# A change to a kernel

A Trainium2 kernel in raw Bass for eight cores. Each change is traced through the code before it is run; then its result is given, and at the end why.

## The inputs

From the reference program:

~~~python
kernel_name = 'mk_seq_preln_d1_jaxref_1024_644334'
def setup_inputs(seed: int = 0):
    np.random.seed(seed)
    _w = jnp.asarray
    def _L0_attn_setup():
        import jax, jax.numpy as jnp
        import numpy as np
        B, S, D = (4, 4096, 1024)
        key = jax.random.key(seed)
        ks = jax.random.split(key, 7)
        scale = 1.0 / np.sqrt(D)
        return {'x': jax.random.normal(ks[0], (B, S, D), dtype=jnp.float32), 'Wk': jax.random.normal(ks[1], (D, D), dtype=jnp.float32) * scale, 'bk': jax.random.normal(ks[2], (D,), dtype=jnp.float32) * scale, 'Wv': jax.random.normal(ks[3], (D, D), dtype=jnp.float32) * scale, 'bv': jax.random.normal(ks[4], (D,), dtype=jnp.float32) * scale, 'Wq': jax.random.normal(ks[5], (D, D), dtype=jnp.float32) * scale, 'bq': jax.random.normal(ks[6], (D,), dtype=jnp.float32) * scale}
    _L0_attn_in = _L0_attn_setup()
    def _L0_ffn_setup():
        import jax, jax.numpy as jnp
        import numpy as np
        MODEL_DIM = 1024
        HIDDEN = 2048
        NUM_GROUPS = 2
        EXPERTS_PER_GP = 4
        NUM_EXPERTS = NUM_GROUPS * EXPERTS_PER_GP
        TOP_K = 2
        B, T = (2, 2048)
        def _swiglu(x):
            a, b = jnp.split(x, 2, axis=-1)
            return jax.nn.silu(a) * b
        key = jax.random.key(seed)
        ks = jax.random.split(key, 7)
        s = 0.02
        return {'x': jax.random.normal(ks[0], (B, T, MODEL_DIM), jnp.float32), 'w_in': jax.random.normal(ks[1], (HIDDEN * 2, MODEL_DIM), jnp.float32) * s, 'w_out': jax.random.normal(ks[2], (MODEL_DIM, HIDDEN), jnp.float32) * s, 'w1': jax.random.normal(ks[3], (HIDDEN * 2, MODEL_DIM), jnp.float32) * s, 'w2': jax.random.normal(ks[4], (NUM_EXPERTS, MODEL_DIM, HIDDEN), jnp.float32) * s, 'wg': jax.random.normal(ks[5], (NUM_GROUPS, MODEL_DIM), jnp.float32) * s, 'we': jax.random.normal(ks[6], (NUM_EXPERTS, MODEL_DIM), jnp.float32) * s, 'gb': jnp.zeros((NUM_GROUPS,), jnp.float32), 'eb': jnp.zeros((NUM_EXPERTS,), jnp.float32)}
    _L0_ffn_in = _L0_ffn_setup()
    _d = {
        "L0_attn_x": _L0_attn_in["x"],
        "L0_attn_Wk": _L0_attn_in["Wk"],
        "L0_attn_bk": _L0_attn_in["bk"],
        "L0_attn_Wv": _L0_attn_in["Wv"],
        "L0_attn_bv": _L0_attn_in["bv"],
        "L0_attn_Wq": _L0_attn_in["Wq"],
        "L0_attn_bq": _L0_attn_in["bq"],
        "L0_ffn_w_in": _L0_ffn_in["w_in"],
        "L0_ffn_w_out": _L0_ffn_in["w_out"],
        "L0_ffn_w1": _L0_ffn_in["w1"],
        "L0_ffn_w2": _L0_ffn_in["w2"],
        "L0_ffn_wg": _L0_ffn_in["wg"],
        "L0_ffn_we": _L0_ffn_in["we"],
        "L0_ffn_gb": _L0_ffn_in["gb"],
        "L0_ffn_eb": _L0_ffn_in["eb"],
    }
    _x0 = _d["L0_attn_x"]
    _d["L0_attn_x"] = jax.random.normal(jax.random.fold_in(jax.random.key(seed), 1), (4, 8192, 1024), dtype=_x0.dtype)
    del _x0
    return _d
~~~

## The kernel

This version passes the check below. Parts that the changes do not touch are left out, as marked.

~~~python
import math
from collections import deque
from contextlib import ExitStack
import numpy as np
import ml_dtypes
import concourse.bass as bass
import concourse.mybir as mybir
from concourse.bass_utils import run_bass_kernel_spmd
F32 = mybir.dt.float32
BF16 = mybir.dt.bfloat16
I32 = mybir.dt.int32
ALU = mybir.AluOpType
ACTF = mybir.ActivationFunctionType
AX = mybir.AxisListType
BF = ml_dtypes.bfloat16
D = 1024
HID = 2048
NE = 8
NCORES = 8
BIG = 1e30
SB0 = 16640
C0 = 1.0 / 32.0
CLASSES = ((0, 1), (0, 2), (0, 3), (1, 3), (1, 2), (2, 3),
           (4, 5), (4, 6), (4, 7), (5, 7), (5, 6), (6, 7))
def _chunkmaj(a, p=128):
    R, C = a.shape
    return np.ascontiguousarray(
        a.reshape(R // p, p, C).transpose(1, 0, 2).reshape(p, (R // p) * C)
    )
def _make_consts():
    N = D
# ... lines 32 to 57 left out
def _pieces_16(w):
    a = w.reshape(16, 128, 8, 128)
    return np.ascontiguousarray(a.transpose(0, 3, 2, 1).reshape(16, 128, 1024))
def build_nc(T=4096, TP=4096):
    assert T == 4096 and TP == 4096
    NT = T // 128
    NPT = TP // 128
    nc = bass.Bass("TRN2", target_bir_lowering=False)
    x_d = nc.dram_tensor("x", [T, D], F32, kind="ExternalInput")
    xp_d = nc.dram_tensor("xp", [TP, D], F32, kind="ExternalInput")
    mask_d = nc.dram_tensor("mask", [128, 1], F32, kind="ExternalInput")
    wk_d = nc.dram_tensor("Wk", [128, 8 * D], F32, kind="ExternalInput")
    wv_d = nc.dram_tensor("Wv", [128, 8 * D], F32, kind="ExternalInput")
    wq_d = nc.dram_tensor("Wq", [128, 8 * D], F32, kind="ExternalInput")
    bk_d = nc.dram_tensor("bk", [128, 8], F32, kind="ExternalInput")
    bv_d = nc.dram_tensor("bv", [128, 8], F32, kind="ExternalInput")
    bq_d = nc.dram_tensor("bq", [128, 8], F32, kind="ExternalInput")
    ft_d = nc.dram_tensor("ft", [128, 4 * D], BF16, kind="ExternalInput")
    gm_d = nc.dram_tensor("gmat", [128, 8 * 512], BF16, kind="ExternalInput")
    id_d = nc.dram_tensor("ident", [128, 128], F32, kind="ExternalInput")
    lt_d = nc.dram_tensor("ltri", [128, 128], F32, kind="ExternalInput")
    wia_d = nc.dram_tensor("w_inT_a", [16, 128, D], F32, kind="ExternalInput")
    wib_d = nc.dram_tensor("w_inT_b", [16, 128, D], F32, kind="ExternalInput")
    w1a_d = nc.dram_tensor("w1T_a", [16, 128, D], F32, kind="ExternalInput")
    w1b_d = nc.dram_tensor("w1T_b", [16, 128, D], F32, kind="ExternalInput")
    wo_d = nc.dram_tensor("w_outT", [128, 16 * D], F32, kind="ExternalInput")
    w2_d = nc.dram_tensor("w2T", [NE, 128, 16 * D], F32, kind="ExternalInput")
    wg_d = nc.dram_tensor("wgT", [128, 80], F32, kind="ExternalInput")
    gb_d = nc.dram_tensor("gbeb", [128, 10], F32, kind="ExternalInput")
    out_d = nc.dram_tensor("out", [T, D], F32, kind="ExternalOutput")
    x1s_d = nc.dram_tensor("x1s", [T, D], F32)
    hi_d = nc.dram_tensor("hi_s", [T, D], BF16)
    hs_d = nc.dram_tensor("hs_s", [NT, 128, 16, 128], BF16)
    y0_d = nc.dram_tensor("y0_s", [T, D], F32)
    rec_d = nc.dram_tensor("rec_s", [T, 16], F32)
    PE, DVE, ACT, SP, PL = nc.tensor, nc.vector, nc.scalar, nc.sync, nc.gpsimd
    with ExitStack() as glob:
        sem = lambda name: glob.enter_context(nc.semaphore(name))
        def at(name, kb, shape, dt):
            return nc.alloc_sbuf_tensor_at(name, shape, dt, offset=SB0 + int(kb * 1024))
        cofs = [204 * 1024]
        def cst(name, shape, dt):
            n = shape[1] * (2 if dt == BF16 else 4)
            o = cofs[0]
            cofs[0] += (n + 31) // 32 * 32
            assert SB0 + cofs[0] <= 229368
            return nc.alloc_sbuf_tensor_at(name, shape, dt, offset=SB0 + o)
# ... lines 105 to 131 left out
        P = [glob.enter_context(nc.psum_tensor(f"P{i}", [128, D], F32)) for i in range(4)]
        hiT = at("hiT", 0, [128, 8 * T], BF16)
# ... lines 134 to 136 left out
        CST = 128
# ... lines 138 to 158 left out
        ss = [sem(f"ss{i}") for i in range(2)]
# ... lines 160 to 170 left out
        sc_k = sem("sc_k")
        sc_v = sem("sc_v")
        sc_cq = sem("sc_cq")
# ... lines 174 to 186 left out
        sv_x1 = sem("sv_x1")
# ... lines 188 to 191 left out
        sc_hT = sem("sc_hT")
        s_hst = [sem(f"s_hst{i}") for i in range(2)]
        with ExitStack() as stA:
# ... lines 195 to 204 left out
            with ExitStack() as stF:
# ... lines 206 to 218 left out
                def wsrc(p, k):
                    return wch[:, (p % 3 * 2 + k) * D:(p % 3 * 2 + k + 1) * D]
                def w_load(p):
                    if p >= 3:
                        PL.wait_ge(sv_w, p - 2)
                    w, jp = divmod(p, 4)
                    for k in range(2):
                        c = jp + 4 * k
                        PL.dma_start(wsrc(p, k), w_ds[w].ap()[:, c * D:(c + 1) * D]
                                     ).then_inc(s_w[p % 3], 16)
                def w_sum(p):
                    ACT.wait_ge(s_w[p % 3], 32 * (p // 3 + 1))
                    for k in range(2):
                        ai = ACT.activation(junk[:, k * D:(k + 1) * D], wsrc(p, k), ACTF.Identity, scale=-1.0 / D,
                                            accum_out=wsum[:, 2 * p + k:2 * p + k + 1])
                    ACT.drain()
                    ACT.nop().then_inc(sc_w, 1)
# ... lines 236 to 273 left out
                def fold_evac(g, ps):
                    w, dc = divmod(g, 8)
                    ACT.wait_ge(st_f, g + 1)
                    dst = wts[w][:, dc * D:(dc + 1) * D].rearrange("p (r e k) -> p e r k", r=2, e=2)
                    src = ps.ap().rearrange("p (e r k) -> p e r k", r=2, e=2)
                    ACT.activation(dst, src, ACTF.Identity,
                                   scale=math.sqrt(2.0) if w == 0 else 1.0).then_inc(sc_f, 1)
                for p in range(3):
                    w_load(p)
# ... lines 283 to 295 left out
                GTOT = NPT + NT
# ... lines 297 to 300 left out
                def xsrc(g):
                    return xf[:, (g % 4) * D:(g % 4 + 1) * D]
                def sp_load(g):
                    if g >= 4:
                        SP.wait_ge(*(done[g - 4] if g - 4 < NPT else (sv_td, g - 3 - NPT)))
                    ap = xp_t[g] if g < NPT else x_t[g - NPT]
                    s = sx[g % 4]
                    cnt_sp[g % 4] += 16
                    ld_need[g] = (s, cnt_sp[g % 4])
                    SP.dma_start(xsrc(g), ap).then_inc(s, 16)
                def d_stats(g):
                    DVE.wait_ge(*ld_need[g])
                    if g >= 4 and done[g - 4][0] is sc_ap:
                        DVE.wait_ge(*done[g - 4])
                    DVE.bn_stats(stats[:, 0:6], xsrc(g)[:, 0:512])
                    DVE.bn_stats(stats[:, 6:12], xsrc(g)[:, 512:1024])
                    DVE.drain()
                    DVE.bn_aggr(aggr[:, 2 * (g % 4):2 * (g % 4) + 2], stats[:, :])
                    DVE.drain()
                    DVE.engine_nop().then_inc(sv_st, 1)
# ... lines 321 to 353 left out
                def a_lnapply(g):
                    r = g % 4
                    t = g - NPT
                    ACT.wait_ge(sv_st, g + 1)
                    if g >= 4 and done[g - 4][0] is sv_ln:
                        ACT.wait_ge(*done[g - 4])
                    if t >= 2:
                        ACT.wait_ge(st_xT, t - 1)
                    ACT.activation(rcol[:, 2 * r + 1:2 * r + 2], aggr[:, 2 * r + 1:2 * r + 2],
                                   ACTF.Ln, bias=eps_c[:, 0:1])
                    ACT.activation(m2c[:, r:r + 1], aggr[:, 2 * r:2 * r + 1], ACTF.Copy, scale=-1.0)
                    ACT.drain()
                    ACT.activation(rcol[:, 2 * r:2 * r + 1], rcol[:, 2 * r + 1:2 * r + 2],
                                   ACTF.Exp, scale=-0.5)
                    ACT.drain()
                    ACT.activation(m2c[:, r:r + 1], m2c[:, r:r + 1], ACTF.Identity,
                                   scale=rcol[:, 2 * r:2 * r + 1], bias=posc[:, 0:1])
                    ACT.drain()
                    dst = xln_all[:, g * D:(g + 1) * D] if t < 0 else xln_b[:, (g % 2) * D:(g % 2 + 1) * D]
                    ACT.activation(dst, xsrc(g), ACTF.Identity,
                                   scale=rcol[:, 2 * r:2 * r + 1], bias=m2c[:, r:r + 1]
                                   ).then_inc(sc_ap, 1)
                    cnt_ln["act"] += 1
                    done[g] = (sc_ap, cnt_ln["act"])
                BANK = [P[i // 2][:, (i % 2) * 512:(i % 2 + 1) * 512] for i in range(8)]
                STREAM = ((0, 0, 512, 0, 0), (0, 512, 1024, 1, 0), (1, 128, 640, 2, 0),
# ... lines 380 to 382 left out
                REST = ((5, 640, 1024, 7, 0), (7, 896, 1024, 7, 384))
# ... lines 384 to 395 left out
                def gram_evac(eng, part):
                    r, a, b, k, o = part
                    f = ACT.copy if eng is ACT else DVE.tensor_copy
                    return f(m_sb[:, r * D + a:r * D + b], BANK[k][:, o:o + b - a])
                def gram_tr(r, k):
# ... lines 401 to 406 left out
                    DVE.tensor_copy(
                        m_sb.ap().rearrange("p (q n) -> p q n", q=8)[:, r + 1:8, r * 128:(r + 1) * 128],
                        b[:, 0:(7 - r) * 128].rearrange("p (q n) -> p q n", n=128)).then_inc(sv_mt, 1)
                def p_trX(t):
                    PE.wait_ge(*done[NPT + t])
                    if t == 0:
                        PE.wait_ge(sv_m, 8)
                    else:
                        PE.wait_ge(sc_k, t)
                    xl = xln_b[:, (t % 2) * D:(t % 2 + 1) * D]
                    for cc in range(8):
                        mi = PE.matmul(ps_kv[:, cc * 128:(cc + 1) * 128],
                                       xl[:, cc * 128:(cc + 1) * 128], id_b[:, :],
                                       start=True, stop=True)
                    mi.then_inc(st_xT, 1)
                def a_evacX(t):
                    ACT.wait_ge(st_xT, t + 1)
                    if t >= 2:
                        ACT.wait_ge(st_v, 2 * (t - 1))
                    ACT.copy(xT_b[:, (t % 2) * D:(t % 2 + 1) * D], ps_kv[:, :]).then_inc(sc_xT, 1)
                def _pj(ps, xt, wt, dc, h):
                    return PE.matmul(ps[:, 512 * h:512 * (h + 1)],
                                     xt[:, dc * 128:(dc + 1) * 128],
                                     wt[:, dc * D + 512 * h: dc * D + 512 * (h + 1)],
                                     start=(dc == 0), stop=(dc == 7))
                def p_projK(t):
                    PE.wait_ge(sc_xT, t + 1)
                    xt = xT_b[:, (t % 2) * D:(t % 2 + 1) * D]
                    for dc in range(8):
                        for h in range(2):
                            mi = _pj(ps_kv, xt, wtk_b, dc, h)
                    mi.then_inc(st_k, 1)
                def p_projQ(t, h):
                    if t >= 1 and h == 0:
                        PE.wait_ge(sc_cq, t)
                    xt = xT_b[:, (t % 2) * D:(t % 2 + 1) * D]
                    for dc in range(8):
                        mi = _pj(ps_q, xt, wtq_b, dc, h)
                    if h == 1:
                        mi.then_inc(st_q, 1)
                def a_evacK(t):
                    ACT.wait_ge(st_k, t + 1)
                    if t >= 1:
                        ACT.wait_ge(sv_kv, t)
                    ACT.copy(kvs_b[:, 0:D], ps_kv[:, :]).then_inc(sc_k, 1)
                def p_projV(t):
                    if t == 0:
                        PE.wait_ge(sv_cr, 1)
                    elif t == 1:
                        PE.wait_ge(sc_v, 2)
                    elif t >= 2:
                        PE.wait_ge(sv_x1, t - 1)
                    xt = xT_b[:, (t % 2) * D:(t % 2 + 1) * D]
                    for h in range(2):
                        for dc in range(8):
                            mi = _pj(ps_id, xt, wtv_b, dc, h)
                        mi.then_inc(st_v, 1)
                def a_evacV(t, h):
                    ACT.wait_ge(st_v, 2 * t + h + 1)
                    ACT.copy(kvs_b[:, D + 512 * h:D + 512 * (h + 1)],
                             ps_id[:, 512 * h:512 * (h + 1)]).then_inc(sc_v, 1)
                def cmul(dst_ap, pa, pb, half=None, conj=False):
                    t1, t2 = prod[:, 0:512], prod[:, 512:1024]
                    t3, t4 = prod[:, 1024:1536], prod[:, 1536:2048]
# ... lines 471 to 487 left out
                    DVE.drain()
                def d_products(t):
                    DVE.wait_ge(sc_v, 2 * t + 1)
                    if t >= 2:
                        DVE.wait_ge(st_cm, t - 1)
                    cmul(kv_b[:, (t % 2) * D:(t % 2 + 1) * D],
                         kvs_b[:, 0:D], kvs_b[:, D:2 * D], (sc_v, 2 * t + 2))
                    DVE.engine_nop().then_inc(sv_kv, 1)
                def p_cum(t):
                    PE.wait_ge(sv_kv, t + 1)
                    if t == 0:
                        PE.wait_ge(sv_cr, 1)
                    else:
                        PE.wait_ge(sc_cc, t)
                        PE.wait_ge(sc_qT, t)
                        if t >= 2:
                            PE.wait_ge(sc_hT, t - 1)
                    kv = kv_b[:, (t % 2) * D:(t % 2 + 1) * D]
                    for h in range(2):
                        PE.matmul(ps_tr[:, 512 * h:512 * (h + 1)], e127[:, :],
                                  cqs_b[:, 512 * h:512 * (h + 1)], start=True, stop=False)
                        mi = PE.matmul(ps_tr[:, 512 * h:512 * (h + 1)], lt_b[:, :],
                                       kv[:, 512 * h:512 * (h + 1)], start=False, stop=True)
                    mi.then_inc(st_cm, 1)
                def a_evacC(t):
                    ACT.wait_ge(st_cm, t + 1)
                    if t >= 1:
                        ACT.wait_ge(sv_q1, t)
                    ACT.copy(cqs_b[:, 0:D], ps_tr[:, :]).then_inc(sc_cc, 1)
                def a_evacQ(t):
                    ACT.wait_ge(st_q, t + 1)
                    if t >= 1:
                        ACT.wait_ge(sv_q1, t)
                    ACT.copy(cq2_b[:, :], ps_q[:, :]).then_inc(sc_cq, 1)
                def d_queried(t):
                    DVE.wait_ge(sc_cc, t + 1)
                    DVE.wait_ge(sc_cq, t + 1)
                    if t >= 1:
                        DVE.wait_ge(sc_nm, t)
                        DVE.wait_ge(st_qT, t)
                    cmul(qd_b[:, :], cqs_b[:, 0:D], cq2_b[:, :], conj=True)
                    DVE.engine_nop().then_inc(sv_q1, 1)
                def a_norm(t):
                    ACT.wait_ge(sv_q1, t + 1)
                    if t >= 1:
                        ACT.wait_ge(sv_sc, t)
                    ACT.activation(sq_f[:, :], qd_b[:, :], ACTF.Square, accum_out=nrm[:, 0:1])
                def a_norm2(t):
                    ACT.drain()
                    ACT.activation(nrm[:, 1:2], nrm[:, 0:1], ACTF.Ln)
                    ACT.drain()
                    ACT.activation(nrm[:, 2:3], nrm[:, 1:2], ACTF.Exp, scale=0.5)
                    ACT.drain()
                    ACT.nop().then_inc(sc_nm, 1)
                def d_qsc(t):
                    r = 2 * (t % 2)
                    DVE.wait_ge(sc_nm, t + 1)
                    DVE.tensor_scalar(nrm[:, 3:4], nrm[:, 2:3], 1e-9, None, ALU.add)
                    DVE.drain()
                    DVE.reciprocal(qsc[:, r:r + 1], nrm[:, 3:4])
                    DVE.drain()
                    DVE.tensor_scalar(qsc[:, r + 1:r + 2], qsc[:, r:r + 1], -1.0, None, ALU.mult)
                    DVE.drain()
                    DVE.engine_nop().then_inc(sv_sc, 1)
                def p_trQ(t):
                    PE.wait_ge(sv_q1, t + 1)
                    PE.wait_ge(sc_cq, t + 1)
                    for cc in range(8):
                        mi = PE.transpose(psA16[:, cc * 128:(cc + 1) * 128],
                                          qd_b[:, cc * 128:(cc + 1) * 128], id_b[:, :])
                    mi.then_inc(st_qT, 1)
                def a_evacQn(t):
                    ACT.wait_ge(st_qT, t + 1)
                    if t >= 1:
                        ACT.wait_ge(st_id, t)
                    ACT.copy(qT_b[:, :], psA16).then_inc(sc_qT, 1)
                def p_idft(t):
                    PE.wait_ge(sc_qT, t + 1)
                    if t == 0:
                        PE.wait_ge(s_gm, 16)
                    if t + 1 < NT:
                        PE.wait_ge(sc_v, 2 * (t + 2))
                    else:
                        PE.wait_ge(sv_x1, t)
                    for h in range(2):
                        for i, fc in enumerate((0, 1, 4, 5)):
                            fc += 2 * h
                            mi = PE.matmul(ps_id[:, 512 * h:512 * (h + 1)],
                                           qT_b[:, fc * 128:(fc + 1) * 128],
                                           gm_b[:, fc * 512:(fc + 1) * 512],
                                           start=(i == 0), stop=(i == 3))
                    mi.then_inc(st_id, 1)
                def d_x1(t):
                    g = NPT + t
                    DVE.wait_ge(st_id, t + 1)
                    if t >= 2:
                        DVE.wait_ge(ss[t % 2], 16 * (t // 2))
                    x1 = x1_sb[:, (t % 2) * D:(t % 2 + 1) * D]
                    DVE.wait_ge(sv_sc, t + 1)
                    r = 2 * (t % 2)
                    ev = ps_id[:, 0:512].rearrange("p (o n) -> p o n", o=1).broadcast_to((128, 2, 512))
                    od = ps_id[:, 512:1024]
                    DVE.scalar_tensor_tensor(x1.rearrange("p (o n) -> p o n", o=2), ev,
                                             qsc[:, r:r + 1],
                                             xsrc(g).rearrange("p (o n) -> p o n", o=2),
                                             ALU.mult, ALU.add)
                    DVE.drain()
                    DVE.scalar_tensor_tensor(x1[:, 0:512], od, qsc[:, r:r + 1], x1[:, 0:512],
                                             ALU.mult, ALU.add)
                    DVE.scalar_tensor_tensor(x1[:, 512:1024], od, qsc[:, r + 1:r + 2],
                                             x1[:, 512:1024], ALU.mult, ALU.add)
                    DVE.drain()
                    DVE.engine_nop().then_inc(sv_x1, 1)
                    DVE.engine_nop().then_inc(sv_td, 1)
                SP.wait_ge(s_w[0], 32)
                for g0 in range(3):
                    sp_load(g0)
# ... lines 605 to 616 left out
                def fold_w(w):
                    for g in range(8 * w, 8 * w + 8):
                        if g >= 4:
                            PE.wait_ge(sc_f, g - 3)
                        fold(g, P[g % 4])
                def evac2(i):
                    for g in (2 * i, 2 * i + 1):
                        fold_evac(g, P[g % 4])
# ... lines 625 to 676 left out
                def diag(dc):
# ... lines 678 to 686 left out
                    mi.then_inc(st_o, 1)
                    DVE.wait_ge(st_o, 1 if dc == 0 else 2 * dc)
                    q = (dc % 2) * 2048
                    for j, (A, B) in enumerate(((0, 0), (1, 1), (0, 1), (1, 0))):
# ... lines 691 to 695 left out
                def osum(dc):
                    PE.wait_ge(sv_m, dc + 1)
                    q = (dc % 2) * 2048
                    for j in range(4):
                        mi = PE.matmul(acc_ps[j], one_b[:, :], hh[:, q + j * 512:q + (j + 1) * 512],
                                       start=(dc == 0), stop=(dc == 7))
                    mi.then_inc(st_o, 1)
# ... lines 703 to 726 left out
            kvs_b = at("kvs_b", 174, [128, 2 * D], BF16)
            x1_sb = at("x1_sb", 182, [128, 2 * D], F32)
            sq_f = at("sq_f", 168, [128, D], F32)
            hi_b = [at("hi0_b", 172, [128, D], BF16), at("hi1_b", 180, [128, D], BF16)]
            cq2_b = at("cq2_b", 178, [128, D], BF16)
            hi_t = hi_d.ap().rearrange("(n p) d -> n p d", p=128)
            def d_st2(t):
                r = t % 2
                x1 = x1_sb[:, r * D:(r + 1) * D]
                DVE.bn_stats(st2[:, 0:6], x1[:, 0:512])
                DVE.bn_stats(st2[:, 6:12], x1[:, 512:1024])
                DVE.drain()
                DVE.bn_aggr(ag2[:, 2 * r:2 * r + 2], st2[:, :])
                DVE.drain()
                DVE.engine_nop().then_inc(sv_l2, 1)
            def a_ln2(t):
                r = t % 2
                ACT.wait_ge(sv_l2, t + 1)
                if t >= 2:
                    ACT.wait_ge(sv_hi, t - 1)
                ACT.activation(rc2[:, 2 * r + 1:2 * r + 2], ag2[:, 2 * r + 1:2 * r + 2],
                               ACTF.Ln, bias=eps_c[:, 0:1])
                ACT.drain()
                ACT.activation(rc2[:, 2 * r:2 * r + 1], rc2[:, 2 * r + 1:2 * r + 2],
                               ACTF.Exp, scale=-0.5)
                ACT.drain()
                ACT.nop().then_inc(sc_l2, 1)
            def d_hi(t):
                r = t % 2
                DVE.wait_ge(sc_l2, t + 1)
                if t >= 2:
                    DVE.wait_ge(s_hst[r], 16 * (t // 2))
                    DVE.wait_ge(st_hT, t - 1)
                DVE.tensor_scalar(hi_b[r][:, :], x1_sb[:, r * D:(r + 1) * D],
                                  ag2[:, 2 * r:2 * r + 1], rc2[:, 2 * r:2 * r + 1],
                                  ALU.subtract, ALU.mult)
                DVE.drain()
                DVE.engine_nop().then_inc(sv_hi, 1)
            def p_trH(t, bank=psB16):
                PE.wait_ge(sv_hi, t + 1)
                PE.wait_ge(sc_cq, min(t + 2, NT))
                r = t % 2
                for cc in range(8):
                    mi = PE.transpose(bank[:, cc * 128:(cc + 1) * 128],
                                      hi_b[r][:, cc * 128:(cc + 1) * 128],
                                      id_b[:, :])
                mi.then_inc(st_hT, 1)
            def a_evacH(t, bank=psB16):
                ACT.wait_ge(st_hT, t + 1)
                ACT.copy(hiT3[:, :, t * 128:(t + 1) * 128],
                         bank.rearrange("p (dc n) -> p dc n", dc=8)).then_inc(sc_hT, 1)
            def sp_hi(t):
                r = t % 2
                SP.wait_ge(sv_hi, t + 1)
                SP.dma_start(hi_t[t], hi_b[r][:, :]).then_inc(s_hst[r], 16)
            def sp_x1(t):
                SP.wait_ge(sv_x1, t + 1)
                SP.dma_start(x1s_t[t, :, :], x1_sb[:, (t % 2) * D:(t % 2 + 1) * D]
                             ).then_inc(ss[t % 2], 16)
            p_trX(0)
            a_evacX(0)
            p_projK(0)
            a_evacK(0)
            p_projQ(0, 0)
            p_projQ(0, 1)
            p_projV(0)
            a_evacV(0, 0)
            a_evacV(0, 1)
            d_products(0)
            for t in range(NT):
                g = NPT + t
                nxt = t + 1 < NT
                if g + 3 < GTOT:
                    sp_load(g + 3)
                p_cum(t)
                a_evacC(t)
                if nxt:
                    p_trX(t + 1)
                    a_evacX(t + 1)
                if t >= 1:
                    p_idft(t - 1)
                a_evacQ(t)
                if nxt:
                    p_projK(t + 1)
                    p_projV(t + 1)
                    p_projQ(t + 1, 0)
                if g + 2 < GTOT:
                    d_stats(g + 2)
                    a_lnapply(g + 2)
                if t >= 1:
                    d_x1(t - 1)
                    d_st2(t - 1)
                    sp_x1(t - 1)
                d_queried(t)
                if nxt:
                    a_evacK(t + 1)
                if t >= 1:
                    a_ln2(t - 1)
                    d_hi(t - 1)
                    sp_hi(t - 1)
                if nxt:
                    a_evacV(t + 1, 0)
                a_norm(t)
                if nxt:
                    a_evacV(t + 1, 1)
                a_norm2(t)
                if t >= 1:
                    p_trH(t - 1)
                    a_evacH(t - 1)
                p_trQ(t)
                a_evacQn(t)
                if nxt:
                    p_projQ(t + 1, 1)
                    d_products(t + 1)
                d_qsc(t)
            p_idft(NT - 1)
            d_x1(NT - 1)
            d_st2(NT - 1)
            a_ln2(NT - 1)
            d_hi(NT - 1)
            SP.wait_ge(sv_x1, NT)
            SP.dma_start(x1s_t[NT - 1, :, :],
                         x1_sb[:, ((NT - 1) % 2) * D:((NT - 1) % 2 + 1) * D]
                         ).then_inc(ss[(NT - 1) % 2], 16)
            sp_hi(NT - 1)
        s_wi = [sem(f"s_wi{i}") for i in range(4)]
        s_wo = sem("s_wo")
        st_s1 = sem("st_s1")
        sc_sil = sem("sc_sil")
        sv_g1 = sem("sv_g1")
        st_y = sem("st_y")
        sv_y = sem("sv_y")
        s_xl = [sem(f"s_xl{i}") for i in range(4)]
        s_yo = [sem(f"s_yo{i}") for i in range(4)]
        st_rt = sem("st_rt")
        sv_rt = sem("sv_rt")
        sc_rt = sem("sc_rt")
        sp_io = sem("sp_io")
        s_rec = sem("s_rec")
        s_rs = sem("s_rs")
        s_ga = [sem(f"s_ga{i}") for i in range(3)]
        st_sT = sem("st_sT")
        sc_sT = sem("sc_sT")
        s_hso = [sem(f"s_hso{i}") for i in range(2)]
        s_hg = [sem(f"s_hg{i}") for i in range(8)]
        s_hs = [sem(f"s_hs{i}") for i in range(4)]
        s_we = [sem(f"s_we{e}") for e in range(NE)]
        sv_t = sem("sv_t")
        s_emp = [sem(f"s_emp{j}") for j in range(4)]
        s_ful = [sem(f"s_ful{j}") for j in range(4)]
        s_fre = [sem(f"s_fre{j}") for j in range(4)]
        s_sc = [sem(f"s_sc{i}") for i in range(4)]
        s_ag = [sem(f"s_ag{i}") for i in range(4)]
        gT = at("gT", 64, [128, 16 * 2048], BF16)
        wo_b = at("wo_b", 128, [128, 16 * D], BF16)
        x1r = at("x1r", 160, [128, 4 * D], F32)
        gat = at("gat", 176, [128, 3 * D], BF16)
        recs = at("recs", 182, [128, NT * 16], F32)
        wir = at("wir", 184, [128, 4 * 2 * D], BF16)
        WS = (4 * D, 6 * D, 0, 2 * D)
        sil = at("sil", 200, [128, 4 * 512], BF16)
        hst = [at(f"hst{i}", 64 + 16 * i, [128, NT * 256], BF16) for i in range(2)]
        wR = at("wR", 0, [128, 160 * 512], BF16)
        hsr = at("hsr", 64, [128, 4 * 2048], BF16)
        acc = at("acc", 160, [128, 4 * D], F32)
        SLOT = [128 * 512, 96 * 512, 0, 32 * 512]
        rofs = [160 * 1024, 176 * 1024]
        def rtile(name, n, dt=F32, late=0):
            o = rofs[late]
            rofs[late] += (n * (2 if dt == BF16 else 4) + 31) // 32 * 32
            assert rofs[late] <= (176, 182)[late] * 1024
            return nc.alloc_sbuf_tensor_at(name, [128, n], dt, offset=SB0 + o)
        def b3(t, k):
            return t.ap().rearrange("p (t k) -> p t k", k=k)
        def bc(ap, k):
            return ap.broadcast_to((128, NT, k))
        gl = b3(rtile("gl", NT * 10), 10)
        gd = rtile("gd", NT * 2)
# ... lines 905 to 936 left out
        cnt = {"v": 0, "c": 0, "t": 0}
        def dv(f, hand=False):
            def run():
                i = f()
                DVE.drain()
                if hand:
                    DVE.engine_nop().then_inc(sv_rt, 1)
            rq.append(run)
            if hand:
                cnt["v"] += 1
            return cnt["v"]
        def build_routing():
            TT, TS, STT = DVE.tensor_tensor, DVE.tensor_scalar, DVE.scalar_tensor_tensor
            RX = AX.X
            def iota(pat, base, mult, n, dst):
                k = len(iotas)
                src = rtile(f"ii{k}", n, I32)
                iotas.append((pat, base, mult, n, src[:, :]))
                dv(lambda: DVE.tensor_copy(dst, src[:, :]))
            rec_f = rec.rearrange("p t k -> p (t k)")
            rq.append(lambda: DVE.wait_ge(st_hT, NT))
# ... lines 958 to 964 left out
            iota([[-1, 8]], 8, 0, 8, desc[:, 0, :])
            def first():
                DVE.wait_ge(st_rt, 1)
                return TT(gl, P[2][:, 0:320].rearrange("p (t k) -> p t k", k=10),
                          gbb.ap().rearrange("p (o k) -> p o k", o=1).broadcast_to((128, NT, 10)),
                          ALU.add)
            dv(first)
            dv(lambda: TT(sel1, gl[:, :, 1:2], gl[:, :, 0:1], ALU.is_gt))
            dv(lambda: TT(gmx, gl[:, :, 1:2], gl[:, :, 0:1], ALU.max))
# ... lines 974 to 981 left out
            dv(lambda: DVE.reduce_max(m8[:, :, 0], msk, axis=RX))
            h1 = dv(lambda: TT(msk, msk, bc(m8, 8), ALU.subtract), hand=True)
            def exps():
                ACT.wait_ge(sv_rt, h1)
                ACT.activation(ge[:, :], gd[:, :], ACTF.Exp)
                ACT.activation(eex_t[:, :], msk_t[:, :], ACTF.Exp)
                ACT.drain()
                ACT.nop().then_inc(sc_rt, 1)
                DVE.wait_ge(sc_rt, 1)
# ... lines 991 to 1014 left out
            def prefix():
                PE.wait_ge(sv_rt, hp)
                PE.matmul(P[2][:, 512:896], lt_b[:, :], cls[:, :], start=True, stop=True)
                PE.matmul(P[3][:, 0:384], one_b[:, :], cls[:, :], start=True, stop=True
                          ).then_inc(st_rt, 1)
                DVE.wait_ge(st_rt, 2)
# ... lines 1021 to 1027 left out
            dv(lambda: DVE.reduce_sum(posf[:, :, 0], scn.ap().rearrange("p (k t) -> p t k", k=12), axis=RX))
            hs_ = dv(lambda: TS(pos_i[:, :], posf[:, :, 0], -1.0, None, ALU.add), hand=True)
            def scatter():
                PL.wait_ge(sv_rt, hs_)
                for t in range(NT):
                    PL.indirect_dma_start(
                        rec_d[:, :], bass.IndirectOffsetOnAxis(ap=pos_i[:, t:t + 1], axis=0),
                        rec[:, t, :], None, bounds_check=bnd, oob_is_err=True
                    ).then_inc(s_rec, 16)
                SP.wait_ge(s_rec, 16 * NT)
                SP.dma_start(b3(recs, 16), rec_d.ap().rearrange("(t p) k -> p t k", p=128)
                             ).then_inc(s_rs, 16)
            rq.append(scatter)
            cnt["pos"] = hs_
            rq.append(None)
            recs3 = b3(recs, 16)
            rq.append(lambda: DVE.wait_ge(s_rs, 16))
            cnt["tok"] = dv(lambda: DVE.tensor_copy(tok_i[:, :], recs3[:, :, 0]), hand=True)
            hn = dv(lambda: TS(b3(ind, 8), recs3[:, :, 1:9], 0.0, None, ALU.is_gt), hand=True)
            def totals():
                PE.wait_ge(sv_rt, hn)
                PE.wait_ge(sv_y, 16)
                PE.matmul(P[3][:, 512:768], one_b[:, :], ind[:, :], start=True, stop=True
                          ).then_inc(st_rt, 1)
                DVE.wait_ge(st_rt, 3)
            rq.append(totals)
            need3 = b3(need, 8)
            code3 = code.ap().rearrange("p (t j) -> p t j", j=4)
            dv(lambda: TS(need[:, :], P[3][:, 512:768], 0.5, None, ALU.is_gt))
            dv(lambda: STT(code3, need3[:, :, 4:8], 2.0, need3[:, :, 0:4], ALU.mult, ALU.add))
            dv(lambda: TT(tmp[:, :], need[:, :], tcol[:, :], ALU.mult))
            dv(lambda: DVE.tensor_reduce(fe[:, 0:8], tmp.ap().rearrange("p (t e) -> p e t", e=8),
                                         axis=RX, op=ALU.max))
            cnt["fin"] = dv(lambda: DVE.tensor_copy(fl[:, :], fe[:, :]), hand=True)
        def pump(n):
            for _ in range(n):
                if rq and rq[0] is not None:
                    rq.popleft()()
        build_routing()
        RFIN, RTOK, RPOS = cnt["fin"], cnt["tok"], cnt["pos"]
        def s1_end(gi):
            return 4 * (gi + 1) if gi < 32 else 128 + 8 * (gi - 31)
        def w_load(gi):
            s = gi % 4
            if gi >= 4:
                PL.wait_ge(st_s1, s1_end(gi - 4))
            hc = gi % 16
            pa, pb = (wia_d, wib_d) if gi < 32 else (w1a_d, w1b_d)
            PL.dma_start(wir[:, WS[s]: WS[s] + D], pa.ap()[hc]).then_inc(s_wi[s], 16)
            PL.dma_start(wir[:, WS[s] + D: WS[s] + 2 * D], pb.ap()[hc]).then_inc(s_wi[s], 16)
        def ab_step(gi, k, rhs, dst, first):
            s = gi % 4
            pa = P[0][:, (k % 2) * 512:(k % 2 + 1) * 512]
            pb = P[1][:, (k % 2) * 512:(k % 2 + 1) * 512]
            if first:
                PE.wait_ge(s_wi[s], 32 * (gi // 4 + 1))
            if k >= 2:
                PE.wait_ge(sv_g1, k - 1)
            for dc in range(8):
                PE.matmul(pa, wir[:, WS[s] + dc * 128: WS[s] + (dc + 1) * 128], rhs(dc),
                          start=(dc == 0), stop=(dc == 7))
            for dc in range(8):
                mi = PE.matmul(pb, wir[:, WS[s] + D + dc * 128: WS[s] + D + (dc + 1) * 128],
                               rhs(dc), start=(dc == 0), stop=(dc == 7))
            mi.then_inc(st_s1, 1)
            sl = sil[:, (k % 4) * 512:(k % 4 + 1) * 512]
            ACT.wait_ge(st_s1, k + 1)
            ACT.activation(sl, pa, ACTF.Silu).then_inc(sc_sil, 1)
            DVE.wait_ge(sc_sil, k + 1)
            dst(sl, pb).then_inc(sv_g1, 1)
        def gates():
            PE.wait_ge(s_cst, CST)
            for t in range(NT):
                for dc in range(8):
                    mi = PE.matmul(P[2][:, 10 * t:10 * t + 10],
                                   hiT[:, dc * T + t * 128: dc * T + (t + 1) * 128],
                                   wg_b[:, dc * 10:(dc + 1) * 10],
                                   start=(dc == 0), stop=(dc == 7))
            mi.then_inc(st_rt, 1)
        x1t_d = x1s_d.ap().rearrange("(n p) d -> n p d", p=128)
        y0_t = y0_d.ap().rearrange("(n p) d -> n p d", p=128)
        def x1_load(m):
            s = m % 4
            if m >= 4:
                SP.wait_ge(s_yo[s], 16 * (m // 4))
            SP.dma_start(x1r[:, s * D:(s + 1) * D], x1t_d[m]).then_inc(s_xl[s], 16)
        def y_tile(m):
            ps = P[2 + m % 2]
            s = m % 4
            i = m % 16
            if m == 0:
                PE.wait_ge(s_wo, 32)
                PE.wait_ge(sv_rt, RPOS)
            if i == 0:
                PE.wait_ge(sv_g1, 64 * (m // 16 + 1))
            if m >= 2:
                PE.wait_ge(sv_y, m - 1)
            for hc in range(16):
                for h in range(2):
                    mi = PE.matmul(ps[:, 512 * h:512 * (h + 1)],
                                   gT[:, hc * 2048 + i * 128: hc * 2048 + (i + 1) * 128],
                                   wo_b[:, hc * D + 512 * h: hc * D + 512 * (h + 1)],
                                   start=(hc == 0), stop=(hc == 15))
            mi.then_inc(st_y, 1)
            DVE.wait_ge(st_y, m + 1)
            DVE.wait_ge(s_xl[s], 16 * (m // 4 + 1))
            DVE.tensor_add(x1r[:, s * D:(s + 1) * D], x1r[:, s * D:(s + 1) * D], ps[:, :]
                           ).then_inc(sv_y, 1)
            SP.wait_ge(sv_y, m + 1)
            SP.dma_start(y0_t[m], x1r[:, s * D:(s + 1) * D]).then_inc(s_yo[s], 16)
        def gather(t):
            s = t % 3
            if t >= 3:
                PL.wait_ge(st_sT, t - 2)
            PL.indirect_dma_start(
                gat[:, s * D:(s + 1) * D], None, hi_d[:, :],
                bass.IndirectOffsetOnAxis(ap=tok_i[:, t:t + 1], axis=0),
                bounds_check=bnd, oob_is_err=True).then_inc(s_ga[s], 16)
        def sorted_tr(t):
            s = t % 3
            b = P[t % 4 // 2][:, (t % 2) * 512:(t % 2 + 1) * 512].bitcast(BF16)
            PE.wait_ge(s_ga[s], 16 * (t // 3 + 1))
            if t == 0:
                PE.wait_ge(sv_g1, 128)
            if t >= 4:
                PE.wait_ge(sc_sT, t - 3)
            for cc in range(8):
                mi = PE.transpose(b[:, cc * 128:(cc + 1) * 128],
                                  gat[:, s * D + cc * 128: s * D + (cc + 1) * 128], id_b[:, :])
            mi.then_inc(st_sT, 1)
            ACT.wait_ge(st_sT, t + 1)
            ACT.copy(hiT3[:, :, t * 128:(t + 1) * 128],
                     b.rearrange("p (dc n) -> p dc n", dc=8)).then_inc(sc_sT, 1)
        PL.wait_ge(sv_cr, 1)
        for gi in range(2):
            w_load(gi)
        PL.wait_ge(sv_hi, NT)
        PL.wait_ge(st_id, NT)
        for pat, base, mult, n, dst in iotas:
            PL.iota(dst, pat, base=base, channel_multiplier=mult).then_inc(sp_io, 1)
        for r in range(2):
            PL.wait_ge(ss[r], 16 * (NT // 2))
            PL.wait_ge(s_hst[r], 16 * (NT // 2))
        w_load(2)
        for h2 in range(2):
            PL.dma_start(wo_b[:, h2 * 8 * D:(h2 + 1) * 8 * D],
                         wo_d.ap()[:, h2 * 8 * D:(h2 + 1) * 8 * D]).then_inc(s_wo, 16)
        PE.wait_ge(sc_qT, NT)
        PE.wait_ge(sc_hT, NT - 1)
        PE.wait_ge(sc_k, NT)
        for c in range(2):
            for hc in range(16):
                gi = c * 16 + hc
                w_load(gi + 3)
                for nb in range(4):
                    k = gi * 4 + nb
                    o = c * 2048 + nb * 512
                    go = hc * 2048 + nb * 512
                    if gi == 16 and nb == 0:
                        DVE.wait_ge(st_y, 16)
                    ab_step(gi, k, lambda dc: hiT[:, dc * T + o: dc * T + o + 512],
                            lambda sl, pb: DVE.tensor_mul(gT[:, go:go + 512], sl, pb), nb == 0)
                    if gi >= 1:
                        pump(2)
                if gi == 0:
                    p_trH(NT - 1, P[2][:, 0:512].bitcast(BF16))
                    a_evacH(NT - 1, P[2][:, 0:512].bitcast(BF16))
                    PE.wait_ge(sc_hT, NT)
                    gates()
            pump(1000)
            if c == 0:
                rq.popleft()
                SP.wait_ge(sv_rt, RPOS)
                for m in range(3):
                    x1_load(m)
            else:
                PL.wait_ge(sv_rt, RTOK)
                for t in range(3):
                    gather(t)
            for i in range(16):
                m = c * 16 + i
                if m + 3 < NT:
                    x1_load(m + 3)
                y_tile(m)
                if c == 1:
                    for t in (2 * i, 2 * i + 1):
                        sorted_tr(t)
                        if t + 3 < NT:
                            gather(t + 3)
        def e_load(e):
            o = SLOT[e % 4]
            for h2 in range(2):
                PL.dma_start(wR[:, o + h2 * 8 * D: o + (h2 + 1) * 8 * D],
                             w2_d.ap()[e, :, h2 * 8 * D:(h2 + 1) * 8 * D]).then_inc(s_we[e], 16)
        def hs_load(t):
            s = t % 4
            if t >= 4:
                SP.wait_ge(sv_t, t - 3)
            if t % 4 == 0:
                SP.wait_ge(s_hg[t // 4], 16)
            SP.dma_start(hsr[:, s * 2048:(s + 1) * 2048],
                         hs_d.ap()[t].rearrange("p h n -> p (h n)")).then_inc(s_hs[s], 16)
        def acc_load(t):
            s = t % 4
            if t >= 4:
                PL.wait_ge(s_sc[s], 16 * (t // 4))
            PL.indirect_dma_start(
                acc[:, s * D:(s + 1) * D], None, y0_d[:, :],
                bass.IndirectOffsetOnAxis(ap=tok_i[:, t:t + 1], axis=0),
                bounds_check=bnd, oob_is_err=True).then_inc(s_ag[s], 16)
        PE.wait_ge(sc_sT, NT)
        for hc in range(16):
            gi = 32 + hc
            if gi + 3 < 48:
                w_load(gi + 3)
            if hc == 0:
                PL.wait_ge(st_y, NT)
                e_load(0)
                e_load(1)
            pr = hc // 2
            h3 = hst[pr % 2].ap().rearrange("p (t h n) -> p t h n", t=NT, h=2)
            for nb in range(8):
                k = 128 + hc * 8 + nb
                if hc == 0 and nb == 0:
                    DVE.wait_ge(st_y, NT)
                if hc % 2 == 0 and nb == 0 and pr >= 2:
                    DVE.wait_ge(s_hso[pr % 2], 16 * (pr // 2))
                r4 = lambda ap: ap.rearrange("p (t n) -> p t n", n=128)
                ab_step(gi, k, lambda dc: hiT[:, dc * T + nb * 512: dc * T + (nb + 1) * 512],
                        lambda sl, pb: DVE.tensor_mul(h3[:, nb * 4:nb * 4 + 4, hc % 2, :],
                                                      r4(sl), r4(pb)), nb == 0)
                if hc == 15:
                    SP.wait_ge(sv_g1, k + 1)
                    SP.dma_start(
                        hs_d.ap()[4 * nb:4 * nb + 4, :, 14:16, :].rearrange("t p h n -> p t (h n)"),
                        hst[1].ap().rearrange("p (t n) -> p t n", t=NT)[:, 4 * nb:4 * nb + 4, :]
                    ).then_inc(s_hg[nb], 16)
                    if nb == 4:
                        SP.wait_ge(s_hso[0], 64)
                        SP.wait_ge(s_hso[1], 48)
                        for t in range(3):
                            hs_load(t)
            if hc == 12:
                for s in range(4):
                    PL.wait_ge(s_yo[s], 16 * (NT // 4))
                for t in range(3):
                    acc_load(t)
            if hc % 2 == 1 and hc < 15:
                SP.wait_ge(sv_g1, 128 + 8 * (hc + 1))
                SP.dma_start(hs_d.ap()[:, :, hc - 1:hc + 1, :].rearrange("t p h n -> p t (h n)"),
                             hst[pr % 2].ap().rearrange("p (t n) -> p t n", t=NT)
                             ).then_inc(s_hso[pr % 2], 16)
# ... lines 1280 to 1324 left out
        def visits(eng, one, codes, t):
            eng.reg_load(codes, code[0:1, 4 * t:4 * t + 4])
            for j in range(4):
                with eng.If_ne(codes[j], 0):
                    with eng.If_ne(codes[j], 2):
                        one(t, j)
                    with eng.If_ne(codes[j], 1):
                        one(t, j + 4)
                    eng.end_ifs()
                eng.end_ifs()
        PE.wait_ge(sv_y, NT)
        PE.wait_ge(sv_g1, 256)
        for t in range(NT):
            if t + 3 < NT:
# ... lines 1339 to 1355 left out
        for s in range(4):
            SP.wait_ge(s_sc[s], 16 * (NT // 4))
        for e in range(NE):
            SP.wait_ge(s_we[e], 32)
    return nc
def kernel(L0_attn_x, L0_attn_Wk, L0_attn_bk, L0_attn_Wv, L0_attn_bv,
           L0_attn_Wq, L0_attn_bq, L0_ffn_w_in, L0_ffn_w_out, L0_ffn_w1,
           L0_ffn_w2, L0_ffn_wg, L0_ffn_we, L0_ffn_gb, L0_ffn_eb):
    Bsz, S, _ = L0_attn_x.shape
    T = S // 2
    xf = np.ascontiguousarray(np.asarray(L0_attn_x, dtype=np.float32)).reshape(Bsz * S, D)
    consts = _make_consts()
    def colmaj(v):
        return np.ascontiguousarray(np.asarray(v, dtype=np.float32).reshape(8, 128).T)
# ... lines 1370 to 1412 left out
~~~

## The check

Each version is built for the chip and then run in the instruction-level simulator with its race detector on. The run must end, and the outputs must be finite and agree with the reference within bounds. A version can fail by a data race, a semaphore race, a deadlock, NaN or inf, wrong values, a read of memory that it has not written, or a refusal by the build. The simulator fills memory that was never written with NaN and refuses most reads of bytes that still belong to an earlier tile.

## Change 1, to the kernel above

~~~diff
--- before.py
+++ after.py
@@ -793,62 +793,45 @@
             a_evacV(0, 0)
             a_evacV(0, 1)
             d_products(0)
-            for t in range(NT):
+            for t in range(NT - 1):
                 g = NPT + t
-                nxt = t + 1 < NT
                 if g + 3 < GTOT:
                     sp_load(g + 3)
                 p_cum(t)
                 a_evacC(t)
-                if nxt:
-                    p_trX(t + 1)
-                    a_evacX(t + 1)
+                p_trX(t + 1)
+                a_evacX(t + 1)
                 if t >= 1:
                     p_idft(t - 1)
                 a_evacQ(t)
-                if nxt:
-                    p_projK(t + 1)
-                    p_projV(t + 1)
-                    p_projQ(t + 1, 0)
+                p_projK(t + 1)
+                p_projV(t + 1)
+                p_projQ(t + 1, 0)
                 if g + 2 < GTOT:
                     d_stats(g + 2)
                     a_lnapply(g + 2)
                 if t >= 1:
+                    d_qsc(t - 1)
                     d_x1(t - 1)
                     d_st2(t - 1)
                     sp_x1(t - 1)
                 d_queried(t)
-                if nxt:
-                    a_evacK(t + 1)
+                a_evacK(t + 1)
                 if t >= 1:
                     a_ln2(t - 1)
                     d_hi(t - 1)
                     sp_hi(t - 1)
-                if nxt:
-                    a_evacV(t + 1, 0)
+                a_evacV(t + 1, 0)
+                a_evacV(t + 1, 1)
                 a_norm(t)
-                if nxt:
-                    a_evacV(t + 1, 1)
-                a_norm2(t)
                 if t >= 1:
                     p_trH(t - 1)
                     a_evacH(t - 1)
                 p_trQ(t)
                 a_evacQn(t)
-                if nxt:
-                    p_projQ(t + 1, 1)
-                    d_products(t + 1)
-                d_qsc(t)
-            p_idft(NT - 1)
-            d_x1(NT - 1)
-            d_st2(NT - 1)
-            a_ln2(NT - 1)
-            d_hi(NT - 1)
-            SP.wait_ge(sv_x1, NT)
-            SP.dma_start(x1s_t[NT - 1, :, :],
-                         x1_sb[:, ((NT - 1) % 2) * D:((NT - 1) % 2 + 1) * D]
-                         ).then_inc(ss[(NT - 1) % 2], 16)
-            sp_hi(NT - 1)
+                a_norm2(t)
+                p_projQ(t + 1, 1)
+                d_products(t + 1)
         s_wi = [sem(f"s_wi{i}") for i in range(4)]
         s_wo = sem("s_wo")
         st_s1 = sem("st_s1")
@@ -1075,10 +1058,11 @@
             pa, pb = (wia_d, wib_d) if gi < 32 else (w1a_d, w1b_d)
             PL.dma_start(wir[:, WS[s]: WS[s] + D], pa.ap()[hc]).then_inc(s_wi[s], 16)
             PL.dma_start(wir[:, WS[s] + D: WS[s] + 2 * D], pb.ap()[hc]).then_inc(s_wi[s], 16)
-        def ab_step(gi, k, rhs, dst, first):
+        def ab_banks(k):
+            return [b[:, (k % 2) * 512:(k % 2 + 1) * 512] for b in (P[1:3] if k < 4 else P[0:2])]
+        def ab_pe(gi, k, rhs, first):
             s = gi % 4
-            pa = P[0][:, (k % 2) * 512:(k % 2 + 1) * 512]
-            pb = P[1][:, (k % 2) * 512:(k % 2 + 1) * 512]
+            pa, pb = ab_banks(k)
             if first:
                 PE.wait_ge(s_wi[s], 32 * (gi // 4 + 1))
             if k >= 2:
@@ -1090,11 +1074,23 @@
                 mi = PE.matmul(pb, wir[:, WS[s] + D + dc * 128: WS[s] + D + (dc + 1) * 128],
                                rhs(dc), start=(dc == 0), stop=(dc == 7))
             mi.then_inc(st_s1, 1)
+        def ab_act(k):
             sl = sil[:, (k % 4) * 512:(k % 4 + 1) * 512]
             ACT.wait_ge(st_s1, k + 1)
-            ACT.activation(sl, pa, ACTF.Silu).then_inc(sc_sil, 1)
+            ACT.activation(sl, ab_banks(k)[0], ACTF.Silu).then_inc(sc_sil, 1)
+        def ab_dve(k, dst):
             DVE.wait_ge(sc_sil, k + 1)
-            dst(sl, pb).then_inc(sv_g1, 1)
+            dst(sil[:, (k % 4) * 512:(k % 4 + 1) * 512], ab_banks(k)[1]).then_inc(sv_g1, 1)
+        def ab_step(gi, k, rhs, dst, first):
+            ab_pe(gi, k, rhs, first)
+            ab_act(k)
+            ab_dve(k, dst)
+        def s_rhs(k):
+            o = k // 64 * 2048 + k % 4 * 512
+            return lambda dc: hiT[:, dc * T + o: dc * T + o + 512]
+        def s_dst(k):
+            go = k // 4 % 16 * 2048 + k % 4 * 512
+            return lambda sl, pb: DVE.tensor_mul(gT[:, go:go + 512], sl, pb)
         def gates():
             PE.wait_ge(s_cst, CST)
             for t in range(NT):
@@ -1172,24 +1168,63 @@
         for h2 in range(2):
             PL.dma_start(wo_b[:, h2 * 8 * D:(h2 + 1) * 8 * D],
                          wo_d.ap()[:, h2 * 8 * D:(h2 + 1) * 8 * D]).then_inc(s_wo, 16)
+        z = NT - 1
+        p_cum(z)
+        a_evacC(z)
+        p_idft(z - 1)
+        a_evacQ(z)
+        PE.wait_ge(sc_k, NT)
+        PE.wait_ge(sc_hT, z - 1)
+        ab_pe(0, 0, s_rhs(0), True)
+        ab_pe(0, 1, s_rhs(1), False)
+        d_qsc(z - 1)
+        d_x1(z - 1)
+        d_st2(z - 1)
+        sp_x1(z - 1)
+        ab_act(0)
+        a_ln2(z - 1)
+        ab_dve(0, s_dst(0))
+        d_queried(z)
+        d_hi(z - 1)
+        sp_hi(z - 1)
+        ab_act(1)
+        a_norm(z)
+        ab_dve(1, s_dst(1))
+        ab_pe(0, 2, s_rhs(2), False)
+        p_trH(z - 1)
+        a_evacH(z - 1)
+        p_trQ(z)
+        a_evacQn(z)
+        a_norm2(z)
+        ab_act(2)
+        d_qsc(z)
+        ab_dve(2, s_dst(2))
+        ab_pe(0, 3, s_rhs(3), False)
+        p_idft(z)
+        ab_act(3)
+        ab_dve(3, s_dst(3))
+        d_x1(z)
+        d_st2(z)
+        a_ln2(z)
+        d_hi(z)
+        sp_x1(z)
+        sp_hi(z)
         PE.wait_ge(sc_qT, NT)
-        PE.wait_ge(sc_hT, NT - 1)
-        PE.wait_ge(sc_k, NT)
+        PE.wait_ge(sc_hT, z)
         for c in range(2):
             for hc in range(16):
                 gi = c * 16 + hc
                 w_load(gi + 3)
                 for nb in range(4):
                     k = gi * 4 + nb
-                    o = c * 2048 + nb * 512
-                    go = hc * 2048 + nb * 512
                     if gi == 16 and nb == 0:
                         DVE.wait_ge(st_y, 16)
-                    ab_step(gi, k, lambda dc: hiT[:, dc * T + o: dc * T + o + 512],
-                            lambda sl, pb: DVE.tensor_mul(gT[:, go:go + 512], sl, pb), nb == 0)
                     if gi >= 1:
+                        ab_step(gi, k, s_rhs(k), s_dst(k), nb == 0)
+                    if gi >= 2:
                         pump(2)
-                if gi == 0:
+                if gi == 1:
+                    PE.wait_ge(sv_g1, 4)
                     p_trH(NT - 1, P[2][:, 0:512].bitcast(BF16))
                     a_evacH(NT - 1, P[2][:, 0:512].bitcast(BF16))
                     PE.wait_ge(sc_hT, NT)
~~~

### Trace

1. The diff, hunk by hunk.
 - Loop: `for t in range(NT - 1)`, so t = 0..30. `nxt` goes. `d_qsc(t - 1)` moves from the end of trip t - 1 to trip t, just ahead of `d_x1(t - 1)` (`nrm`, `qsc`, `sv_sc`). `a_evacV(t + 1, 1)` moves ahead of `a_norm`. `a_norm2(t)` moves behind `a_evacQn(t)` (`sc_nm`). The old tail goes.
 - `ab_step` is split into `ab_pe`, `ab_act`, `ab_dve`. `ab_banks(k)` gives `P[1]`, `P[2]` for k < 4 and `P[0]`, `P[1]` otherwise. `s_rhs` and `s_dst` hold the offsets.
 - A new tail for z = 31 is interleaved with FFN steps k = 0..3 (`sil`, `gT`, `st_s1`, `sc_sil`, `sv_g1`).
 - The main loop skips `ab_step` at gi = 0. `pump` starts at gi = 2. The final transpose and `gates` move to gi = 1 behind `PE.wait_ge(sv_g1, 4)`.

2. Moved `d_qsc`: can the loop stall? At t = 1, DVE meets `d_qsc(0)`, which needs `sc_nm` 1, given by `a_norm2(0)` in trip 0. Then `d_x1(0)` needs `st_id` 1 and `sv_sc` 1. `a_norm(1)` needs `sv_sc` 1 and `sv_q1` 2; both come from earlier DVE work. At t = 15, `p_projV(16)` waits `sv_x1` 15, from `d_x1(14)` in the same trip, and `p_idft(14)` stands before it on PE. At t = 30 the counts have the same form, 30 and 31. No cycle.

3. Is `nrm` overwritten early? `a_norm(t)` writes `nrm[:, 0:1]` after `sv_sc` t, which follows `d_qsc(t-1)`'s read of column 2. `qsc` alternates columns by t % 2, and `d_x1` is on the same queue behind a drain. With `a_norm2(t)` after `a_evacQn(t)`, the next reader still waits `sc_nm` t+1. Closed.

4. `a_evacV(t+1, 1)` ahead of `a_norm(t)`: it needs only `st_v` 2t+4. Its target half of `kvs_b` was last read by `d_products(t)`, and `a_evacK(t+1)`, ahead on ACT, waits `sv_kv` t+1. Closed.

5. Does the tail deadlock? PE: `p_cum(31)`, `p_idft(30)`, then `ab_pe` 0 and 1 with no `sv_g1` wait. ACT: `a_evacC(31)`, `a_evacQ(31)`, `ab_act(0)`. DVE: `d_qsc(30)`, `d_x1(30)`, `d_st2(30)`, `ab_dve(0)`, `d_queried(31)`, `d_hi(30)`, `ab_dve(1)`. `ab_pe` 2 needs `sv_g1` 1; `p_trH(30)` needs `sv_hi` 31; `p_trQ(31)` needs `sv_q1` 32; `ab_pe` 3 needs `sv_g1` 2; `p_idft(31)` needs `sc_qT` 32 and `sv_x1` 31. Each is given by an instruction whose own predecessors are met. `w_load(4)` waits `st_s1` 4, which k = 3 gives. No stall.

6. Tail stores: `sp_x1(31)` waits `sv_x1` 32 and `sp_hi(31)` waits `sv_hi` 32, as the removed lines did. SP issue precedes `x1_load`. The PL waits on `ss` and `s_hst` for 256 still total 16 stores per parity. Closed.

7. PSUM of the early FFN steps. Who else uses `P[1]` and `P[2]` when `ab_pe(0, 0)` starts? The binding of `ps_kv`, `ps_q`, `ps_id`, `ps_tr` to `P` is in left-out lines. The waits constrain it. `p_cum` on `ps_tr` waits `sc_qT` and `sc_hT`, so the two transpose banks appear to lie in `ps_tr`; the restored `sc_qT`/`sc_hT` waits before k = 4 fit `P[0]` = `ps_tr`. Four full-width accumulators and four `P` tensors suggest one each, which leaves `P[1]` and `P[2]` as two different ones of the four, most plausibly `ps_kv` and `ps_q`.

8. Is `ps_kv` free? `PE.wait_ge(sc_k, NT)` means `a_evacK(31)` has completed. Yes.

9. Is `ps_q` free? Its last reader is `a_evacQ(31)`: `ACT.copy(cq2_b[:, :], ps_q[:, :]).then_inc(sc_cq, 1)`, bringing `sc_cq` to 32. In the steady loop `p_projQ` protects this with `PE.wait_ge(sc_cq, t)`. List every PE wait before the first `ab_pe` matmul:
 - `p_cum(31)`: `sv_kv` 32, `sc_cc` 31, `sc_qT` 31, `sc_hT` 30.
 - `p_idft(30)`: `sc_qT` 31, `sc_v` 64.
 - then `sc_k` 32, `sc_hT` 30, `s_wi[0]` 32.
 The ACT events among these are all trip 30 or earlier: `a_evacC(30)`, `a_evacQn(30)`, `a_evacV(31, 1)`, `a_evacK(31)`, `a_evacH(29)`. `a_evacQ(31)` is issued after `a_evacC(31)`, which itself waits `st_cm` 32 from `p_cum(31)`. `sv_kv` 32 comes from `d_products(31)`, also before. `s_wi[0]` comes from a DMA gated by `sv_cr`.

10. Could something indirect close it? `ab_pe(0, 1)` has k = 1, so the `k >= 2` wait on `sv_g1` is absent too. It starts the second banks of both tensors. The first PE wait implying `sc_cq` 32 is `sv_g1` 1 in `ab_pe(0, 2)`, through `ab_act(0)` behind `a_evacQ(31)`: after both banks have been written. `p_trH(30)`'s own `sc_cq` 32 wait is later still. Under other bindings the second tensor fares no better: `ps_tr` is read by `a_evacC(31)`, `ps_id` by `d_x1(30)`, and no PE wait covers either. Only `ps_kv` is covered, and both tensors cannot be it.

11. What does the overlap mean? PE writes `P[2]` banks while ACT may still read them. The Trainium skill's PSUM page says that a TensorE write and a ScalarE access to one bank and quadrant must be kept apart by a semaphore, and the hardware does not arbitrate. Work in between (`p_idft(30)`, the eight `pa` matmuls) gives slack in time, not order.

12. Remaining places. `s_rhs(k)` and `s_dst(k)` give k = 0: offsets 0, 0; k = 66: o = 2048 + 1024, go = 1024; k = 127: 3584 and 15·2048 + 1536. They match the old ones. k = 4 writes `P[0]` bank 0 after `sv_g1` 3, `sc_qT` 32 and `sc_hT` 31. The final transpose into `P[2]` follows `sv_g1` 4. `rhs` columns 0..2047 of `hiT` are tiles 0..15, covered by `sc_hT` 30. What formerly occupied `gT`'s first 4 KiB and `sil` is in left-out lines.

13. Weighing: the loop and tail counts hold and no deadlock appears. The missing order between `a_evacQ(31)` and the first two `ab_pe` steps is present on every schedule, resting only on the four accumulators being distinct `P` tensors. The forecast is a data race on a PSUM bank.

Verdict before the run: it fails with a data race (chance of passing: 13 in 100).

### Result

The version failed with a data race.

~~~text
PsumBankConflict: PSUM bank conflict (core 0): Activation READ(P2) and the earlier PE WRITE(P2) both use PSUM bank 4, partitions 0-31, and nothing orders them: the earlier instruction is PE instruction #3435 and engine Activation is only synchronized with PE instructions through #3415.
Prior Instruction I-8794 :  PE Matmult out=[dt.float32@P2_set:[[1024, 128], [1, 512]]] in=[dt.bfloat16@hiT_70_set+12288:[[32768, 128], [1, 512]], dt.bfloat16@wir_8698_set+5504:[[8192, 128], [1, 128]]] start_tensor_calc=False stop_tensor_calc=False tile_size=(128, 128) tile_position=(0, 0) 
Current Instruction I-8779 : ACT TensorCopy out=[dt.bfloat16@cq2_b_1988_set:[[1024, 128], [1, 1024]]] in=[dt.float32@P2_set:[[1024, 128], [1, 1024]]]  update:S[sc_cq]++1
~~~

## Trying a fix

Step 9 found this fault. The message's PE write, I-8794, is the `dc` = 3 `pb` matmul of `ab_pe(0, 0)`; its Activation read, I-8779, is `a_evacQ(31)`. Both touch `P2`, bank 4. PE needs `sc_cq` at 32 before that step, in the tail's waits.

~~~diff
--- before.py
+++ after.py
@@ -1175,4 +1175,5 @@
         a_evacQ(z)
         PE.wait_ge(sc_k, NT)
+        PE.wait_ge(sc_cq, NT)
         PE.wait_ge(sc_hT, z - 1)
         ab_pe(0, 0, s_rhs(0), True)
~~~

`sc_cq` reaches 32 only when `a_evacQ(31)` has read `P2`, so both early FFN steps write that tensor after the read. The copy needs `st_q` 32 and `sv_q1` 31, given by earlier trips, and stands before `ab_act(0)`, so no cycle arises. The remaining risk is a hidden overlap: `P[1]` is likely `ps_kv`, and what lay under the first part of `gT` and under `sil` is not printed. That risk is moderate. Chance of passing: 80 in 100.

The patched version passed the check.

The pass confirms that the one added wait removes the reported conflict and that no deadlock follows; the patched version was not run on a chip. It cures the fault and keeps the interleaved tail. The eight `pa` matmuls of k = 0, which go to `P[1]`, now wait too; a wait just before `pb` would have kept their overlap with the copy. The forecast's reading of `P[1]` was a guess at left-out lines.

## Why change 1 failed

The PSUM page of the Trainium skill decides the case: a TensorE write and a ScalarE read of one bank and quadrant must be ordered by a semaphore. By that page, an overlap on a chip raises an error and corrupts the read; an early overwrite would also lose `cq2_b`'s data. Before the change, P2 was first reused after `PE.wait_ge(sc_qT, NT)`, given by `a_evacQn(31)`, which follows `a_evacQ(31)` on ACT.

The trace in hindsight. Steps 9 and 10 decided it, with a list of the PE waits rather than a judgement of the slack in time. `sv_g1` 1 in `ab_pe(0, 2)` is the first later wait that would have covered the copy.

Step 7 inferred which accumulator lies in `P[2]` from the waits, since the bindings are in left-out lines; the message settles that it is `ps_q`. That `P[1]` is `ps_kv` stays likely and the pass fits it, but the pass alone does not prove it: the added wait would also cover a read of `ps_tr` by `a_evacC(31)`, which stands ahead of `a_evacQ(31)` on ACT. Step 12 left the earlier contents of `gT` and `sil` open; that pass shows no conflict there that the check detects.

To carry over. When work is hoisted above a kernel's tail and given other PSUM tensors, list each tensor's last reader and find, among the waits already issued on TensorE, one that implies that reader has finished; a wait standing later in the queue does not count.
